# A change to a kernel

A Trainium2 kernel in raw Bass. Each change is traced through the code before it is run; then its result is given, and at the end why.

## The inputs

From the reference program:

~~~python
kernel_name = 'mk_gnn_ffn_d4_gnn_r8_af9ec4'
~~~

The reference program's inputs, by name, type and shape:

~~~text
x: float32 [384, 512]
src: int32 [6144]
dst: int32 [6144]
L0_gnn_Wv: float32 [512, 512]
L0_gnn_bv: float32 [512]
L0_gnn_Ww: float32 [1024, 1024]
L0_gnn_bw: float32 [1024]
L0_gnn_Wa: float32 [128, 1]
L0_gnn_ba: float32 [1]
L0_gnn_gamma: float32 [512]
L0_gnn_beta: float32 [512]
L1_gnn_W0: float32 [512, 512]
L1_gnn_b0: float32 [512]
L1_gnn_W1: float32 [512, 512]
L1_gnn_b1: float32 [512]
L1_gnn_W2: float32 [512, 512]
L1_gnn_b2: float32 [512]
L1_gnn_gn_weight: float32 [512]
L1_gnn_gn_bias: float32 [512]
L1_gnn_gn_mean_scale: float32 [512]
L1_ffn_w_up: float32 [256, 512]
L1_ffn_w_down: float32 [512, 256]
L2_gnn_W: float32 [512, 512]
L2_gnn_b: float32 [512]
L2_ffn_w_gating: float32 [512, 6]
L2_ffn_gamma: float32 [512]
L2_ffn_w1: float32 [6, 512, 256]
L2_ffn_w2: float32 [6, 256, 512]
L3_gnn_W_self: float32 [512, 512]
L3_gnn_W_neigh: float32 [512, 512]
L3_gnn_bias: float32 [512]
L3_gnn_gamma: float32 [512]
L3_gnn_beta: float32 [512]
L3_ffn_gate_w: float32 [64, 512]
L3_ffn_gate_b: float32 [64]
L3_ffn_w1: float32 [64, 512, 256]
L3_ffn_w3: float32 [64, 512, 256]
L3_ffn_w2: float32 [64, 256, 512]
~~~

## The kernel

This version passes the check below. Parts that the changes do not touch are left out, as marked.

~~~python
from contextlib import ExitStack
import concourse.bass as bass
from concourse import mybir
N = 384
D = 512
E = 6144
P = 128
NT = N // P
KD = D // P
ET = E // P
H = 8
HD = D // H
# ... lines 13 to 21 left out
NEG = -3.0e38
NEG_FLOOR = -1.0e37
ROUND = 1.5 * 2.0 ** 23
# ... lines 25 to 30 stand in the diff
TOK = 512
CAP = 64
NOV = 8
# ... lines 34 to 40 left out
f16 = mybir.dt.float16
# ... lines 42 to 50 left out
def build(nc, a, out):
    ctx = ExitStack()
    with ctx:
        def sb(name, cols, dt=f32):
            return ctx.enter_context(nc.sbuf_tensor(name, [P, cols], dt))
        sems = {}
        def S(name):
            if name not in sems:
                sems[name] = ctx.enter_context(nc.semaphore(name))
            return sems[name]
        tab_src = nc.dram_tensor("tab_src", (N, ROW), f32, kind="Internal").ap()
        tab_dst = nc.dram_tensor("tab_dst", (N, ROW), f32, kind="Internal").ap()
        score = nc.dram_tensor("score", (N * N, H), f32, kind="Internal").ap()
        tok_tab = nc.dram_tensor("tok_tab", (TOK, D), f32, kind="Internal").ap()
        slot_tab = nc.dram_tensor("slot_tab", (N * E3, 4), i32, kind="Internal").ap()
        pick_out = nc.dram_tensor("pick_out", (N * K3, D), f32, kind="Internal").ap()
        R1 = sb("R1", 18432)
        R2 = sb("R2", 18688)
        WK = R1[:, 15360:18432]
        x_s = sb("x_s", NT * D)
        late = [sb(f"late{j}", n) for j, n in enumerate((3328, 3200, 3072))]
        cnt_s, cntI_s, wq = late[0][:, 0:NT * N], late[0][:, NT * N:2 * NT * N], late[0][:, 2304:3328].bitcast(bf16)
        rows, dinv_bc, rdeg_bc, w_e = (late[1][:, a_:b_] for a_, b_ in ((0, 2048), (2048, 2432), (2432, 2816), (2816, 3200)))
        xn_s, xT_s = late[2][:, 0:NT * D], late[2][:, NT * D:NT * D + KD * N]
# ... lines 75 to 92 stand in the diff
        rec = sb("rec", NT * K3 * 4, i32)
        sm = sb("sm", 1536)
        smi = sb("smi", 32, u32)
        x3 = x_s[:, :].rearrange("p (t d) -> p t d", t=NT)
        xn3 = xn_s[:, :].rearrange("p (t d) -> p t d", t=NT)
        xT = xT_s[:, :].rearrange("p (k n) -> p k n", k=KD)
# ... lines 99 to 113 stand in the diff
        ga = [r1(10240 + ROW * j, ROW) for j in range(7)] + [R2[:, 12288 + ROW * j:12288 + ROW * j + ROW] for j in range(6)]
        gd = [r1(ROW * j, ROW) for j in range(NGD)]
        mt = [r1(3072 * j, 3072).rearrange("p (n h) -> p n h", h=H) for j in range(NT)]
# ... lines 117 to 130 left out
        V = [R2[:, o:o + H * HV].rearrange("p (h c) -> p h c", c=HV) for o in (B0, B0 + H * HV, B0 + 5120)]
# ... lines 132 to 148 left out
        xg = [R2[:, D * j:D * j + D] for j in range(NXG)]
        xeT = [R2[:, 2048 + D * j:2048 + D * j + D].rearrange("p (k n) -> p k n", k=KD) for j in range(2)]
# ... lines 151 to 159 left out
        b2r, b3r, g3r, be3r = (rows[:, D * j:D * j + D] for j in range(4))
# ... lines 161 to 169 left out
        wg_s = sb("wg_s", KD * E2)
        wg = wg_s[:, :].rearrange("p (k n) -> p k n", k=KD)
        iota_m = sb("iota_m", N, f16)
        tok_w = sb("tok_w", NT * E3 * 4, bf16)
        tok_w4 = tok_w[:, :].rearrange("p (t e c) -> p t e c", t=NT, e=E3)
        over_tw = sb("over_tw", NT * NOV * 4, bf16)
        over_tw4 = over_tw[:, :].rearrange("p (t e c) -> p t e c", t=NT, e=NOV)
        slot_tok = sb("slot_tok", NTILE, i32)
        slot_f = sb("slot_f", 2 * NTILE)
        place1_s = sb("place1", NT * E3)
        place1 = place1_s[:, :].rearrange("p (t e) -> p t e", t=NT)
        over_place = sb("over_place", NT * NOV)
        over_place3 = over_place[:, :].rearrange("p (t e) -> p t e", t=NT)
        over_id = sb("over_id", NOV, i32)
        load_s = sb("load_s", E3)
        tri8 = sb("tri8", G3 * G3)
# ... lines 186 to 194 left out
        pb = [ctx.enter_context(nc.psum_tensor(f"bank{j}", [P, 512], f32)) for j in range(8)]
# ... lines 196 to 205 left out
        def V_(name, n):
            if name not in small:
                small[name] = sm[:, used[0]:used[0] + n]
                used[0] += n
                assert used[0] <= 1536
            return small[name]
# ... lines 212 to 214 left out
        def rest(eng, one_expert, before=None, after=None):
# ... lines 216 to 227 left out
        def _(sp):
            sp.dma_start(x3, xin.rearrange(tiles, p=P)).then_inc(S("x_loaded"), 16)
            sp.dma_start(src_i, srcd.rearrange("(p t) -> p t", p=P)).then_inc(S("edges_loaded"), 16)
            sp.dma_start(dst_i, dstd.rearrange("(p t) -> p t", p=P)).then_inc(S("edges_loaded"), 16)
# ... lines 232 to 237 left out
            for t in range(NT):
                sp.wait_ge(S("src_rows_ready"), 2 * t + 2)
                sp.dma_start(tab_src[P * t:P * t + P, :], ab[t]).then_inc(S("src_rows_stored"), 16)
# ... lines 241 to 246 stand in the diff
            sp.dma_start(wu.rearrange("p (k n) -> p k n", k=KD), a["L1_wu"].rearrange(chunks, p=P)).then_inc(S("bit_w_loaded"), 16)
            sp.dma_start(wd.rearrange("p (k n) -> p k n", k=2), a["L1_wd"].rearrange(chunks, p=P)).then_inc(S("bit_w_loaded"), 16)
            sp.wait_ge(S("consts_ready"), 1)
            spare = tok_tab[0:2 * P, :].rearrange("(p c) (j d) -> p c j d", c=2, d=P)[:, 1]
            sp.dma_start(spare, ident[:, None, :].to_broadcast([P, D // P, P])).then_inc(S("tokens_stored"), 16)
            sp.wait_ge(S("no_token_ready"), 5)
            slots = slot_tab.rearrange("(s p e) c -> s p (e c)", s=NT, p=P)
# ... lines 254 to 261 stand in the diff
            for i in range(1, NT):
                sp.dma_start(mt[i], score[N * P * i:N * P * (i + 1), :].rearrange("(p n) h -> p n h", p=P)).then_inc(S(f"read_back{i}"), 16)
            for j, name in enumerate(("L2_b", "L3_bias", "L3_gamma", "L3_beta")):
                sp.dma_start(rows[:, D * j:D * j + D], a[name].partition_broadcast(P)).then_inc(S("rows_loaded"), 16)
# ... lines 266 to 300 left out
            for e in range(E3, E3 + NOV):
                over_e = sp.value_load(over_id[0:1, e - E3:e - E3 + 1], min_val=0, max_val=E3 - 1)
                sp.wait_ge(S("y_psum"), tile_of(e - NWB) + 1)
                sp.dma_start(wbuf[e % NWB], a["L3_w"][bass.ds(over_e, 1)].rearrange("e p n -> p (e n)")).then_inc(S(f"expert_w{e % NWB}"), 16)
            def load_rest(sp, s, e, nth_):
                sp.wait_ge(S("rest_turn"), nth_)
                sp.dma_start(rest_rec[:, :], slot_tab.rearrange("(s p e) c -> s p e c", s=NT, p=P)[s, :, bass.ds(e, 1), :]).then_inc(S("rest_loaded"), 16)
                sp.dma_start(wbuf[0], a["L3_w"][bass.ds(e, 1)].rearrange("e p n -> p (e n)")).then_inc(S("rest_loaded"), 16)
# ... lines 309 to 314 left out
        def _(pool):
            done = [0]
            def step(ins):
                done[0] += 1
                ins.then_inc(S("pool_step"), 1)
                pool.wait_ge(S("pool_step"), done[0])
            imprecise = dict(allow_small_or_imprecise_dtypes=True)
            step(pool.memset(ident[:, :], 0.0))
# ... lines 323 to 330 stand in the diff
            step(pool.tensor_copy(onesb[:, :], ones[:, :]))
            step(pool.iota(iota_h[:, :], pattern=[[1, N]], base=0, channel_multiplier=0, **imprecise))
            step(pool.iota(iota64[:, :], pattern=[[1, E3]], base=0, channel_multiplier=0, **imprecise))
            step(pool.iota(fall48[:, :], pattern=[[0, 3], [-1, 16]], base=16, channel_multiplier=0, **imprecise))
            step(pool.memset(tri8[:, :], 1.0))
            t8 = tri8[:, :].rearrange("p (g m) -> p g m", g=G3)
            step(pool.affine_select(out=t8, in_=t8, compare_op=ALU.is_gt, fill=0.0, base=0,
                                    pattern=[[1, G3], [-1, G3]], channel_multiplier=0))
# ... lines 339 to 341 left out
            step(pool.memset(rec[:, :], 0))
            step(pool.iota(iota_m[:, 0:P], pattern=[[2, P]], base=-TOK, channel_multiplier=0, **imprecise))
            step(pool.iota(iota_m[:, P:N], pattern=[[1, N - P]], base=-2 * P, channel_multiplier=0, **imprecise))
            for table, n in ((tok_w4, E3), (over_tw4, NOV)):
                step(pool.iota(table[:, 0, :, 0], pattern=[[0, n]], base=-TOK, channel_multiplier=2, **imprecise))
                step(pool.iota(table[:, 1:NT, :, 0], pattern=[[P, NT - 1], [0, n]], base=-2 * P, channel_multiplier=1, **imprecise))
            step(pool.memset(V_("zero", 1), 0.0))
            step(pool.memset(V_("minus_round", 1), -ROUND))
            step(pool.memset(V_("plus_round", 1), ROUND))
            step(pool.iota(rec4[:, 0, :, 0], pattern=[[0, K3]], base=0, channel_multiplier=2))
            step(pool.iota(rec4[:, 1:NT, :, 0], pattern=[[P, NT - 1], [0, K3]], base=2 * P, channel_multiplier=1))
            pool.iota(rec4[:, :, :, 1], pattern=[[P * K3, NT], [1, K3]], base=0, channel_multiplier=K3).then_inc(S("consts_ready"), 1)
            pool.memset(ga[NGF - 1], NEG).then_inc(S("no_token_ready"), 1)
            pool.wait_ge(S("no_token_ready"), 5)
            fill = score.rearrange("n h -> (n h)").rearrange("(q p c) -> q p c", p=P, c=1024)
            for q in range(9):
                pool.dma_start(fill[q], ga[NGF - 1][:, 0:1024]).then_inc(S("score_filled"), 16)
            pool.wait_ge(S("edge_idx_ready"), 1)
            pool.wait_ge(S("src_rows_stored"), 16 * NT)
            def gather_src(t):
                j = t % NGF
                if t == NGF - 1:
                    pool.wait_ge(S("score_filled"), 16 * 9)
# ... lines 365 to 371 stand in the diff
                    pool.wait_ge(S("rows_added"), t - NGD + 1)
                pool.indirect_dma_start(out=gd[j], out_offset=None, in_=tab_dst[:, :],
# ... lines 374 to 396 stand in the diff
                step(pool.memset(xg[j], 0.0))
            pool.wait_ge(S("tokens_stored"), 16 * (NT + 1))
            def gather_tokens(i):
# ... lines 400 to 406 left out
                pool.indirect_dma_start(out=xg[j], out_offset=None, in_=tok_tab[:, :],
                                        in_offset=bass.IndirectOffsetOnAxis(ap=slot_tok[:, i:i + 1], axis=0),
                                        bounds_check=TOK - 1, oob_is_err=False).then_inc(S(f"tokens_gathered{j}"), 16)
# ... lines 410 to 413 left out
            def scatter_records():
                pool.wait_ge(S("slots_filled"), 16 * NT)
                for t in range(NT):
                    pool.wait_ge(S("picks_ready"), t + 1)
                    for k in range(K3):
                        c = t * K3 + k
                        pool.indirect_dma_start(out=slot_tab[:, :], out_offset=bass.IndirectOffsetOnAxis(ap=pick_row[:, c:c + 1], axis=0),
                                                in_=rec4[:, t, k, :], in_offset=None, bounds_check=N * E3 - 1,
                                                oob_is_err=False).then_inc(S("slots_written"), 16)
# ... lines 423 to 425 left out
            def move_rest(pool, s, e, nth_):
                pool.wait_ge(S("rest_loaded"), nth_ * 32)
                hold(0)
                pool.indirect_dma_start(out=xg[0], out_offset=None, in_=tok_tab[:, :],
                                        in_offset=bass.IndirectOffsetOnAxis(ap=rest_rec[:, 0:1], axis=0),
                                        bounds_check=TOK - 1, oob_is_err=False).then_inc(S("rest_gathered"), 16)
# ... lines 432 to 435 left out
        def _(pe):
            def transposes(norm, t, src=xn3):
                pe.wait_ge(S("xn_ready"), nth(norm, t + 1))
                for k in range(KD):
                    last = pe.transpose(pb[t][:, P * k:P * k + P], src[:, t, P * k:P * k + P], ident[:, :])
# ... lines 441 to 446 left out
            def keep_busy(bank, products):
                for _ in range(products):
                    pe.matmul(pb[bank][:, :], onesb[:, :], identb[:, None, :].to_broadcast([P, D // P, P]), start=True, stop=True)
# ... lines 450 to 452 left out
            for t in range(NT):
# ... lines 454 to 456 left out
                for half in range(2):
                    if t:
                        pe.wait_ge(S("src_half_ready"), 2 * (t - 1) + half + 1)
                    project(t, 3 + half, xT, Ww[:, 0:4, D * half:D * half + D]).then_inc(S("src_rows_psum"), 1)
            pe.wait_ge(S("Ww_loaded_dst"), 32)
            for t in range(NT):
                for half in range(2):
# ... lines 464 to 482 stand in the diff
                        pe.wait_ge(S("Wv_loaded"), 64)
                    project(v, 3 + v, xT, Wv).then_inc(S("V_psum"), 1)
                pe.wait_ge(S("onehot_ready"), e + 1)
                for s in range(NT):
                    last = pe.matmul(pb[s][:, 0:N], oh[:, e % 2, 0, P * s:P * s + P], oh[:, e % 2, 1, :],
# ... lines 488 to 494 stand in the diff
            for s in range(NT):
                pe.matmul(pb[7][:, 0:N], ones[:, :], cnt[:, s, :], start=(s == 0), stop=(s == NT - 1))
            pe.wait_ge(S("bit_abs_ready"), 2)
            pe.matmul(pb[6][:, 8:10], ones[:, :], V_("wabs", 2), start=True, stop=True).then_inc(S("deg_neigh_psum"), 1)
            pe.wait_ge(S("V_ready"), NT)
            def transpose_scores(i, c):
                pe.wait_ge(S("shifted_ready"), NT * i + c + 1)
                for half in range(2):
# ... lines 503 to 505 left out
                    for j in range(4):
                        last = pe.transpose(pb[u % 2][:, P * j:P * j + P], mt[i][:, P * c:P * c + P, 4 * half + j], ident[:, :])
                    last.then_inc(S("scoresT_psum"), 1)
            def attend(i, c):
# ... lines 510 to 512 left out
                for h in range(H):
# ... lines 514 to 547 left out
            for t in range(NT):
                for k in range(KD):
                    pe.matmul(pb[3 + t][:, P * k:P * k + P], ident[:, :], x3[:, t, P * k:P * k + P], start=(k == 0), stop=False, skip_group_check=True)
            for k in range(KD):
                pe.wait_ge(S("hT_ready"), 2 * KD + k + 1)
                for t in range(NT):
                    last = pe.matmul(pb[3 + t][:, P * k:P * k + P], xT[:, k, P * t:P * t + P], ident[:, :], start=False, stop=True, skip_group_check=True)
# ... lines 555 to 557 left out
            for t in range(NT):
                pe.wait_ge(S("bitq_ready"), t + 1)
                for k in range(KD):
                    last = pe.transpose(pb[t][:, P * k:P * k + P], xn3[:, t, P * k:P * k + P], ident[:, :])
# ... lines 562 to 571 left out
            for t in range(NT):
                pe.wait_ge(S("bitq_ready"), NT + t + 1)
                for c in range(2):
                    last = pe.transpose(pb[t][:, P * c:P * c + P], hb[:, t, P * c:P * c + P], ident[:, :])
# ... lines 576 to 610 left out
            for t in range(NT):
                last = pe.transpose(pb[6][:, 400 + 8 * t:400 + 8 * t + E2], gT[0:E2, 0, P * t:P * t + P], ident[0:E2, 0:E2])
# ... lines 613 to 695 left out
            def find_part(i, lo, hi, o):
                for e, part in parts(i):
                    for t in range(NT):
                        last = pe.matmul(pb[6][part, o:o + hi - lo], slot_oh[i % NOH][:, t, part], tok_w4[:, t, e, lo:hi], start=(t == 0), stop=(t == NT - 1), tile_position=(0, part.start))
# ... lines 700 to 706 left out
            def transpose_tokens(i):
# ... lines 708 to 710 left out
                for k in range(KD):
                    last = pe.transpose(pb[3][:, P * k:P * k + P], xg[i % NXG][:, P * k:P * k + P], ident[:, :])
# ... lines 713 to 723 left out
            def transpose_hidden(i):
# ... lines 725 to 728 left out
                for c in range(2):
                    last = pe.transpose(pb[6][:, P * c:P * c + P], hmid[i % 2][:, P * c:P * c + P], ident[:, :])
# ... lines 731 to 789 left out
            def multiply_rest(pe, s, e, nth_):
                pe.wait_ge(S("rest_gathered"), nth_ * 16)
                for k in range(KD):
                    last = pe.transpose(pb[3][:, P * k:P * k + P], xg[0][:, P * k:P * k + P], ident[:, :])
# ... lines 794 to 799 left out
                for c in range(2):
                    last = pe.transpose(pb[6][:, P * c:P * c + P], hmid[0][:, P * c:P * c + P], ident[:, :])
# ... lines 802 to 813 left out
        def _(act_):
# ... lines 815 to 836 left out
            for t in range(NT):
                for half in range(2):
                    act_.wait_ge(S("src_rows_psum"), 2 * t + half + 1)
                    act_.activation(ab[t][:, D * half:D * half + D], pb[3 + half][:, :], ACT.Copy).then_inc(S("src_half_ready"), 1)
            for t in range(ET):
                act_.wait_ge(S("prod_ready"), t + 1)
                for h in range(H):
                    own = prod[t % 2][:, P * h:P * h + P]
                    act_.activation(own, own, ACT.Copy, accum_out=w_e3[:, t, h:h + 1]).then_inc(S("heads_summed"), 1)
            for u in range(2 * NT * NT):
                act_.wait_ge(S("scoresT_psum"), u + 1)
                act_.activation(pT[u], pb[u % 2][:, :], ACT.Exp).then_inc(S("probs_ready"), 1)
# ... lines 849 to 861 left out
            for l in range(3):
                act_.wait_ge(S("hw_psum"), NT * l + 2)
                act_.activation(xws[:, 1, :], pb[4][:, :], ACT.Copy, scale=V_("dinv", 3)[:, 1:2]).then_inc(S("hw1_ready"), 1)
                for k in range(KD):
                    act_.wait_ge(S("scaled_ready"), KD * l + k + 1)
                    act_.activation(gT[:, k, :], gT[:, k, :], ACT.Relu, bias=bcol[l][:, k:k + 1],
                                    accum_out=V_("gsum", 4)[:, k:k + 1]).then_inc(S("relu_ready"), 1)
                    act_.wait_ge(S("shift_ready"), KD * l + k + 1)
                    act_.activation(sq_scr[:, :], gT[:, k, :], ACT.Square, bias=V_("nshift", 4)[:, k:k + 1],
                                    accum_out=V_("gsq", 4)[:, k:k + 1]).then_inc(S("square_ready"), 1)
# ... lines 872 to 913 left out
            for t in range(NT):
                act_.activation(V_("ex6", 24)[:, 8 * t:8 * t + E2], V_("raw6", 24)[:, 8 * t:8 * t + E2], ACT.Exp,
                                bias=V_("nm6", 3)[:, t:t + 1], accum_out=V_("es6", 3)[:, t:t + 1]).then_inc(S("ex6_ready"), 1)
# ... lines 917 to 977 left out
        def _(dve):
            issued = [0]
            def go(ins):
                issued[0] += 1
                return ins.then_inc(S("dve_step"), 1)
            def settle():
                dve.wait_ge(S("dve_step"), issued[0])
            def one(ins):
                go(ins)
                settle()
            def bc(ap, shape):
                return ap.to_broadcast(shape)
            ts, tt, stt = dve.tensor_scalar, dve.tensor_tensor, dve.scalar_tensor_tensor
# ... lines 991 to 994 left out
            def roots(ins):
                asked[0] += 1
                ins.then_inc(S("root_asked"), 1)
                settle()
                dve.wait_ge(S("root_ready"), asked[0])
            def settle_but(n):
                dve.wait_ge(S("dve_step"), issued[0] - n)
# ... lines 1002 to 1006 left out
            def add_norm(scr):
                def add(t):
                    settle_but(0)
                    stt(x3[:, t, :], scr[:, t, :], rstd[:, t:t + 1], x3[:, t, :], ALU.mult, ALU.add).then_inc(S("x_ready"), 1)
                return add
            def layernorm(src, dst, norm=None, produce=None, produced=None, part=slice(0, D)):
                for step in range(NT + 2):
                    if step < NT and produce is not None:
                        produce(step)
                    if 1 <= step <= NT:
                        if produced is not None:
                            produced(step - 1)
                        go(dve.bn_stats(st[:, step - 1, :], src[:, step - 1, :]))
                    if step >= 2:
                        settle_but(1 if step <= NT else 0)
                        aggregate(step - 2)
                first_root = asked[0] - NT
                for step in range(NT + 1):
                    t = step - 1
                    if step < NT:
                        dve.wait_ge(S("root_ready"), first_root + step + 1)
                        go(dve.reciprocal(rstd[:, step:step + 1], rstd[:, step:step + 1]))
                    if t >= 0:
                        settle_but(1 if step < NT else 0)
# ... lines 1031 to 1035 left out
                if norm is None:
                    settle()
# ... lines 1038 to 1046 left out
                ts(dst[:, t, :], src[:, t, :], mv[:, t, 0:1], rstd[:, t:t + 1], ALU.subtract, ALU.mult).then_inc(S("xn_ready"), 1)
            dve.wait_ge(S("x_loaded"), 16)
            layernorm(x3, xn3, "1")
# ... lines 1050 to 1065 stand in the diff
            go(ts(waR, war, 1.0 - SLOPE, None, ALU.mult))
            settle()
            heads = "p (h c) -> p h c"
            waL3 = bc(waL[:, None, :], [P, H // 2, P])
            def linear_part(row, half, ready, bias=None):
                own, o = lsc[:, D * half:D * half + D].rearrange(heads, h=H // 2), 2 * D + H // 2 * half
                share = row[:, o:o + H // 2]
                one(tt(own, row[:, D * half:D * half + D].rearrange(heads, h=H // 2), waL3, ALU.mult))
# ... lines 1074 to 1083 left out
            for t in range(NT):
                dve.wait_ge(S("src_rows_stored"), 16 * NT)
                dve.wait_ge(S("Ww_loaded_dst"), 32)
                for half in range(2):
                    dve.wait_ge(S("dst_rows_psum"), 2 * t + half + 1)
# ... lines 1089 to 1096 stand in the diff
            for t in range(ET):
                if t >= 2:
                    dve.wait_ge(S("onehot_used"), t - 1)
# ... lines 1100 to 1122 stand in the diff
                    dve.wait_ge(S("V_psum"), v + 1)
                    go(dve.tensor_copy(V[v][:, :, HD], ones[:, 0:H]))
                    tt(V[v][:, :, 0:HD], pb[3 + v][:, :].rearrange(heads, h=H), bvr.rearrange(heads, h=H), ALU.add).then_inc(S("V_ready"), 1)
                if t == 32:
                    dve.wait_ge(S("bit_w_loaded"), 32)
                    dve.tensor_reduce(wabs[:, 0:1], wu, AX, ALU.add, apply_absolute_value=True).then_inc(S("bit_abs_ready"), 1)
# ... lines 1129 to 1135 stand in the diff
                if t >= 2:
                    dve.wait_ge(S("heads_summed"), H * (t - 1))
                stt(prod[t % 2].rearrange(heads, h=H), ga[j][:, 0:2 * D].rearrange(heads, h=H), 0.0, bc(waR[:, None, :], [P, H, P]),
                    ALU.max, ALU.mult).then_inc(S("prod_ready"), 1)
                if t:
                    add_linear(t - 1)
            add_linear(ET - 1)
            dve.wait_ge(S("onehot_used"), ET)
            for s in range(NT):
                go(dve.tensor_copy(cnt[:, s, :], pb[s][:, 0:N]))
            settle()
            go(dve.tensor_copy(cntI_s[:, :], cnt_s[:, :]))
            outdeg = V_("outdeg", 3)
            go(dve.tensor_reduce(outdeg, cnt, AX, ALU.add))
            settle()
            for s in range(NT):
                go(tt(cntI[:, s, P * s:P * s + P], cntI[:, s, P * s:P * s + P], ident[:, :], ALU.add))
            settle()
            dve.engine_nop().then_inc(S("cnt_ready"), 1)
# ... lines 1155 to 1159 left out
            def row_max(i):
                m = nmax[:, H * i:H * i + H]
# ... lines 1162 to 1171 left out
                one(dve.tensor_reduce(m, half_max[:, 0:192].rearrange("p (n h) -> p h n", h=H), AX, ALU.max))
                one(ts(m, m, NEG_FLOOR, -1.0, ALU.max, ALU.mult))
                for c in range(NT):
                    part = mt[i][:, P * c:P * c + P, :]
                    tt(part, part, bc(m[:, None, :], [P, P, H]), ALU.add).then_inc(S("shifted_ready"), 1)
# ... lines 1177 to 1183 left out
            go(ts(wsc, pb[6][:, 8:10], 1.0 / (D * F1), EPS, ALU.mult, ALU.max))
            settle()
# ... lines 1186 to 1190 left out
            def take_attended(t):
                dve.wait_ge(S("attended_psum"), t + 1)
                own = [pb[2 + 2 * t + j][:, 0:4 * HV].rearrange("p (h c) -> p h c", c=HV) for j in range(2)]
                for j in range(2):
                    go(ts(rs[:, H * t + 4 * j:H * t + 4 * j + 4], own[j][:, :, HD], 1e-30, None, ALU.max))
                settle()
                one(dve.reciprocal(rs[:, H * t:H * t + H], rs[:, H * t:H * t + H]))
                for j in range(2):
                    go(tt(y0[:, t, 256 * j:256 * j + 256].rearrange("p (h c) -> p h c", c=HD), own[j][:, :, 0:HD],
                          bc(rs[:, H * t + 4 * j:H * t + 4 * j + 4, None], [P, 4, HD]), ALU.mult))
                settle()
                ts(ye[:, t, :], y0[:, t, :], 0.0, None, ALU.min).then_inc(S("ymin_ready"), 1)
                go(stt(yr[:, t, :], y0[:, t, :], 0.0, xn3[:, t, :], ALU.max, ALU.add))
            def add_elu(t):
# ... lines 1205 to 1209 left out
                go(stt(yr[:, t, :], y0[:, t, :], mv[:, t, 0:1], g0r, ALU.subtract, ALU.mult))
# ... lines 1211 to 1225 left out
            go(stt(first, xn3[:, :, 64:112], 0.5, bc(fall48[:, None, :], [P, NT, 48]), ALU.is_gt, ALU.mult))
            go(ts(mark, xn3[:, :, 0], 0.5, None, ALU.is_gt))
            go(ts(flags[:, :, 1:3], xn3[:, :, 39:41], 0.5, None, ALU.is_gt))
            go(ts(V_("rstd_1", 3), rstd, 1.0, None, ALU.add))
            settle()
            far = V_("far", 9)
            go(dve.tensor_reduce(far, V_("first", 144).rearrange("p (c i) -> p c i", i=16), AX, ALU.max))
            stt(V_("nmr", 3), mv[:, :, 0], -1.0, rstd, ALU.mult, ALU.mult).then_inc(S("shifter_in_ready"), 1)
            go(tt(both, shl, shr, ALU.mult))
            settle()
# ... lines 1236 to 1239 left out
            settle()
# ... lines 1241 to 1245 left out
            settle()
            go(ts(val, ii[:, :, 1], 4, None, ALU.logical_shift_left))
            go(tt(amp, shl, shr, ALU.add))
            settle()
            go(tt(val, val, ii[:, :, 0], ALU.bitwise_or))
            go(ts(amp, amp, 2.0, None, ALU.mult))
            settle()
            go(tt(left, val, ii[:, :, 2], ALU.logical_shift_left))
            go(tt(right, val, ii[:, :, 2], ALU.logical_shift_right))
            settle()
# ... lines 1256 to 1258 left out
            settle()
            go(dve.tensor_copy(leftf, left))
            go(tt(rightf, rightf, shr, ALU.mult))
            settle()
# ... lines 1263 to 1266 left out
            settle()
# ... lines 1268 to 1270 left out
            settle()
            ones2 = first[:, :, 0:32].rearrange("p t (c i) -> p t c i", i=16)
            one(tt(ones2, bc(iota64[:, None, None, 0:16], [P, NT, 2, 16]), bc(nibs[:, :, :, None], [P, NT, 2, 16]), ALU.is_equal))
            go(tt(first[:, :, 0:32], first[:, :, 0:32], bc(amp[:, :, None], [P, NT, 32]), ALU.mult))
            settle()
# ... lines 1276 to 1284 left out
            def shift(l, k):
                dve.wait_ge(S("relu_ready"), KD * l + k + 1)
                stt(nshift[:, k:k + 1], gsum[:, k:k + 1], -1.0 / N, bcol[5][:, k:k + 1], ALU.mult, ALU.mult).then_inc(S("shift_ready"), 1)
            def graph_norm(l, k):
# ... lines 1289 to 1292 left out
                one(stt(add, nshift[:, k:k + 1], m, bcol[4][:, k:k + 1], ALU.mult, ALU.add))
                ts(xT[:, k, :], gT[:, k, :], m, add, ALU.mult, ALU.add).then_inc(S("hT_ready"), 1)
            one(dve.reciprocal(dinv_bc[:, :], dinv_bc[:, :]))
            def quantise_weights(j, w):
                q, low = wq[:, 1024 * j:1024 * j + 1024], WK[:, 1536:2048].bitcast(bf16)
                go(ts(q, w, half_sc[:, j:j + 1], None, ALU.is_gt))
                one(ts(low, w, half_sc[:, 2 + j:3 + j], None, ALU.is_lt))
                one(tt(q, q, low, ALU.subtract))
                dve.engine_nop().then_inc(S("wq_ready"), 1)
# ... lines 1302 to 1335 left out
            settle()
# ... lines 1337 to 1350 left out
            settle()
# ... lines 1352 to 1361 left out
            def add_bit_linear(t):
                dve.wait_ge(S("bit_psum"), NT + t + 1)
                stt(x3[:, t, :], pb[3 + t][:, :], isc[:, t:t + 1], x3[:, t, :], ALU.mult, ALU.add).then_inc(S("x_ready"), 1)
            layernorm(x3, xn3, "5", add_bit_linear, x_tile_ready(3))
            for t in range(NT):
                dve.wait_ge(S("graph5_psum"), t + 1)
                dve.wait_ge(S("bias5_ready"), t + 1)
                stt(xws[:, t, :], pb[3 + t][:, :], dis[:, t:t + 1], xws[:, t, :], ALU.mult, ALU.add).then_inc(S("hw5_ready"), 1)
# ... lines 1370 to 1388 left out
            dve.engine_nop().then_inc(S("gate6_raw6_ready"), 1)
# ... lines 1390 to 1392 left out
            for t in range(NT):
# ... lines 1394 to 1402 left out
                settle()
                one(ts(gm6[:, 8 * t:8 * t + 8], iota64[:, 0:8], idx[:, t:t + 1], den6[:, t:t + 1], ALU.is_equal, ALU.mult))
            def add_expert6(e, t):
# ... lines 1406 to 1409 left out
                stt(x3[:, t, :], pb[(3, 4, 5, 7)[j % 4]][:, :], gm6[:, 8 * t + e:8 * t + e + 1], x3[:, t, :],
# ... lines 1411 to 1420 left out
            dve.engine_nop().then_inc(S("x_ready"), NT)
# ... lines 1422 to 1426 left out
            for t in range(NT):
# ... lines 1428 to 1431 left out
                go(stt(ye7[:, t, :], y6[:, t, :], mv[:, t, 0:1], g3r, ALU.subtract, ALU.mult))
                dve.wait_ge(S("root_ready"), asked[0])
                one(dve.reciprocal(rstd[:, t:t + 1], rstd[:, t:t + 1]))
                stt(x3[:, t, :], ye7[:, t, :], rstd[:, t:t + 1], x3[:, t, :], ALU.mult, ALU.add).then_inc(S("x_ready"), 1)
# ... lines 1436 to 1440 left out
            one(tt(biased, scores8, bc(gateb[:, None, :], [P, NT, E3]), ALU.add))
# ... lines 1442 to 1444 left out
            settle()
# ... lines 1446 to 1448 left out
            other, own = bc(g3[:, :, None, :], [P, NT, G3, G3]), bc(g3[:, :, :, None], [P, NT, G3, G3])
# ... lines 1450 to 1472 left out
            def onehots(i):
                if i >= NOH:
                    dve.wait_ge(S("slots_psum"), i - NOH + 1)
                for e, part in parts(i):
                    for t in range(NT):
                        if e < E3:
                            ts(slot_oh[i % NOH][:, t, part], iota_h[:, 1:CAP + 1], place1[:, t, e:e + 1], None, ALU.is_equal).then_inc(S("slot_onehot"), 1)
                        else:
                            ts(slot_oh[i % NOH][:, t, part], iota_h[:, CAP + 1:CAP + OVER + 1], over_place3[:, t, e - E3:e - E3 + 1], None, ALU.is_equal).then_inc(S("slot_onehot"), 1)
            def take_slots(i):
                dve.wait_ge(S("slots_psum"), i + 1)
                v = pb[6][:, F3:F3 + 4]
                ts(slot_tok[:, i:i + 1], v[:, 0:1], float(TOK), None, ALU.add).then_inc(S("slot_ready"), 1)
# ... lines 1486 to 1497 left out
            def spread_slots(i):
# ... lines 1499 to 1501 left out
                ts(spread[i % NSM], iota_m[:, :], slot_f[:, 2 * i:2 * i + 1], None, ALU.is_equal).then_inc(S("spread_ready"), 1)
            def split_result(i):
# ... lines 1504 to 1506 left out
                stt(y_left, pb[7][:, :], slot_f[:, 2 * i + 1:2 * i + 2], y_part[i % 2][0], ALU.mult, ALU.subtract).then_inc(S("y_left_ready"), 1)
# ... lines 1508 to 1545 left out
            def take_code(i):
                dve.wait_ge(S("slots_psum"), i)
                ts(slot_tok[:, i:i + 1], pb[6][:, F3:F3 + 1], float(TOK), None, ALU.add).then_inc(S("early_codes"), 1)
                dve.tensor_copy(slot_f[:, 2 * i:2 * i + 1], pb[6][:, F3:F3 + 1]).then_inc(S("early_codes"), 1)
            onehots(1)
            for e, part in parts(0):
                for t in range(NT):
                    ts(first_oh[:, t, part], iota_h[:, 1:CAP + 1], place1[:, t, e:e + 1], None, ALU.is_equal).then_inc(S("first_onehot"), 1)
# ... lines 1554 to 1623 left out
            def gate_rest(dve, s, e, nth_):
# ... lines 1625 to 1627 left out
                ts(rest_code, rest_tok, -float(TOK), None, ALU.add).then_inc(S("rest_named"), 1)
                dve.wait_ge(S("rest_named"), 2 * nth_)
                ts(rest_oh, iota_m[:, :], rest_code, rest_rec[:, 2:3].bitcast(f32), ALU.is_equal, ALU.mult).then_inc(S("rest_spread"), 1)
# ... lines 1631 to 1636 left out
def kernel(x, src, dst, **w):
# ... lines 1638 to 1663 left out
    ins = {k: nc.dram_tensor(k, v.shape, mybir.dt.from_np(v.dtype), kind="ExternalInput").ap() for k, v in arrays.items()}
# ... lines 1665 to 1668 left out
~~~

## The check

Each version is built for the chip and then run in the instruction-level simulator with its race detector on. The run must end, and the outputs must be finite and agree with the reference within bounds. A version can fail by a data race, a semaphore race, a deadlock, NaN or inf, wrong values, a read of memory that it has not written, or a refusal by the build. The simulator fills memory that was never written with NaN and refuses most reads of bytes that still belong to an earlier tile. The race detector takes semaphore waits and drains, with what follows from them, as order. Queue order serves between TensorE's matmuls and transposes, except in the row-tile case below; on another engine it does not order a compute instruction's write after an earlier compute instruction's read, whatever the distance. It also counts as data races, when nothing orders them, two engines on one PSUM bank and 32-partition quadrant, reads included; two matmuls from different row tiles of one tiling mode into one bank and quadrant; and two Pool instructions in which different Q7 cores both read or both write the same 16 partitions, the cores being counted from each operand's start partition. A wait on an engine's compute instruction covers its earlier compute instructions. Most reads of SBUF or PSUM bytes last written under another tensor's name are refused, padding included.

## Change 1, to the kernel above

~~~diff
--- before.py
+++ after.py
@@ -25,6 +25,7 @@
 SLOPE = 0.01
 ROW = 2 * D + H
 NGF = 13
+NEARLY = 9
 NGD = 6
 V_FROM = 4
 NWB = 11
@@ -75,18 +76,15 @@
         cols = sb("cols", 28)
         gateb = sb("gateb", E3)
         ident = sb("ident", P)
-        ident16 = sb("ident16", 2 * P, f16)
         identb = sb("identb", P, bf16)
         onesb = sb("onesb", P, bf16)
-        before_s = sb("before_s", 2 * P)
-        ones, tri = before_s[:, 0:P], before_s[:, P:2 * P]
+        ones = sb("ones", P)
         trib = sb("trib", P, bf16)
         iota_h = sb("iota_h", N, f16)
         iota64 = sb("iota64", E3)
         fall48 = sb("fall48", 48)
         e_i = sb("e_i", 3 * ET, i32)
-        e_f = sb("e_f", 4 * ET)
-        e_h = sb("e_h", 2 * ET, f16)
+        e_f = sb("e_f", 2 * ET)
         slot0 = sb("slot0", E3 * 4, i32)
         rest_rec = sb("rest_rec", 4, i32)
         most = sb("most", 1, i32)
@@ -99,15 +97,13 @@
         cnt = cnt_s[:, :].rearrange("p (t n) -> p t n", t=NT)
         cntI = cntI_s[:, :].rearrange("p (t n) -> p t n", t=NT)
         src_i, dst_i, row_i = (e_i[:, j * ET:(j + 1) * ET] for j in range(3))
-        src_f, dst_f, key_f, dup_f = (e_f[:, j * ET:(j + 1) * ET] for j in range(4))
-        src_h, dst_h = e_h[:, 0:ET], e_h[:, ET:2 * ET]
+        src_f, dst_f = (e_f[:, j * ET:(j + 1) * ET] for j in range(2))
         w_e3 = w_e[:, :].rearrange("p (t h) -> p t h", h=H)
         rec4 = rec[:, :].rearrange("p (t k c) -> p t k c", t=NT, k=K3)
         def r1(o, n, **kw):
             return R1[:, o:o + n]
         Ww = r1(0, 8192).rearrange("p (c n) -> p c n", c=8)
         Wv = r1(8192, 2048).rearrange("p (k n) -> p k n", k=KD)
-        dup_s = R2[:, 1024:1536].bitcast(bf16)
         prod = [R2[:, 1536:2560], r1(ROW * NGD, 1024)]
         lsc = prod[0]
         ab = [R2[:, 2560 + ROW * j:2560 + ROW * j + ROW] for j in range(NT)]
@@ -241,6 +237,7 @@
             for t in range(NT):
                 sp.wait_ge(S("dst_rows_ready"), 2 * t + 2)
                 sp.dma_start(tab_dst[P * t:P * t + P, :], ab[t]).then_inc(S("dst_rows_stored"), 16)
+            sp.wait_ge(S("rows_added"), 3)
             sp.dma_start(Wv, a["L0_Wv"].rearrange(chunks, p=P)).then_inc(S("Wv_loaded"), 16)
             for row, name in ((bvr, "L0_bv"), (g0r, "L0_gamma"), (b0r, "L0_beta")):
                 sp.dma_start(row, a[name].partition_broadcast(P)).then_inc(S("Wv_loaded"), 16)
@@ -254,8 +251,7 @@
             for q in range(NT):
                 sp.dma_start(slots[q], slot0[:, :]).then_inc(S("slots_filled"), 16)
             sp.wait_ge(S("V_ready"), NT)
-            for j in range(2):
-                sp.wait_ge(S(f"scores_stored{j}"), 8 * ET)
+            sp.wait_ge(S("scores_stored"), 16 * ET)
             own = score[0:N * P, :].rearrange("(p n) h -> p n h", p=P)
             sp.dma_start(mt[0][:, 0:N // 2], own[:, 0:N // 2]).then_inc(S("half_back"), 16)
             sp.dma_start(mt[0][:, N // 2:N], own[:, N // 2:N]).then_inc(S("read_back0"), 16)
@@ -323,8 +319,6 @@
             step(pool.affine_select(out=ident[:, :], in_=ident[:, :], compare_op=ALU.not_equal, fill=1.0, base=0,
                                     pattern=[[-1, P]], channel_multiplier=1))
             step(pool.memset(ones[:, :], 1.0))
-            step(pool.affine_select(out=tri[:, :], in_=ones[:, :], compare_op=ALU.is_gt, fill=0.0, base=0,
-                                    pattern=[[-1, P]], channel_multiplier=1))
             step(pool.affine_select(out=trib[:, :], in_=ones[:, :], compare_op=ALU.is_gt, fill=0.0, base=0,
                                     pattern=[[1, P]], channel_multiplier=-1))
             step(pool.tensor_copy(identb[:, :], ident[:, :]))
@@ -365,7 +359,7 @@
                 if t >= NGF:
                     pool.wait_ge(S("rows_added"), t - NGD + 1)
                 pool.indirect_dma_start(out=ga[j], out_offset=None, in_=tab_src[:, :],
-                                        in_offset=bass.IndirectOffsetOnAxis(ap=src_i[:, t:t + 1], axis=0)).then_inc(S("first_src_rows") if t < NGF else S(f"edge_rows{t % NGD}"), 16)
+                                        in_offset=bass.IndirectOffsetOnAxis(ap=src_i[:, t:t + 1], axis=0)).then_inc(S("first_src_rows") if t < NEARLY else S("next_src_rows") if t < NGF else S(f"edge_rows{t % NGD}"), 16)
             def gather_dst(t):
                 j = t % NGD
                 if t >= NGD:
@@ -374,23 +368,24 @@
                                         in_offset=bass.IndirectOffsetOnAxis(ap=dst_i[:, t:t + 1], axis=0)).then_inc(S(f"edge_rows{j}"), 16)
             def scatter_score(t):
                 pool.wait_ge(S("w_ready"), t + 1)
-                if t >= 2:
-                    pool.wait_ge(S(f"scores_stored{t % 2}"), 16 * (t // 2))
                 pool.indirect_dma_start(out=score[:, :], out_offset=bass.IndirectOffsetOnAxis(ap=row_i[:, t:t + 1], axis=0),
                                         in_=w_e3[:, t, :], in_offset=None, bounds_check=N * N - 1,
-                                        oob_is_err=False).then_inc(S(f"scores_stored{t % 2}"), 16)
-            for t in range(NGF):
+                                        oob_is_err=False).then_inc(S("scores_stored"), 16)
+            for t in range(NEARLY):
                 gather_src(t)
             pool.wait_ge(S("dst_rows_stored"), 16 * NT)
             for t in range(4):
                 gather_dst(t)
+            for t in range(NEARLY, NGF):
+                gather_src(t)
             for t in range(ET):
-                if t >= 1:
-                    scatter_score(t - 1)
+                if t >= 2:
+                    scatter_score(t - 2)
                 if t + 4 < ET:
                     gather_dst(t + 4)
                 if NGF <= t + 4 < ET:
                     gather_src(t + 4)
+            scatter_score(ET - 2)
             scatter_score(ET - 1)
             pool.wait_ge(S("x_ready"), NT * 6)
             for j in range(1, NXG):
@@ -464,19 +459,9 @@
                     if t:
                         pe.wait_ge(S("dst_half_ready"), 2 * (t - 1) + half + 1)
                     project(t, (5, 0)[half], xT, Ww[:, 4:8, D * half:D * half + D]).then_inc(S("dst_rows_psum"), 1)
-            pe.wait_ge(S("edge_idx_ready"), 1)
             pe.wait_ge(S("src_half_ready"), 2 * NT)
             pe.wait_ge(S("dst_half_ready"), 2 * NT)
             for e in range(ET):
-                if e % 4 == 0:
-                    g = e // 4
-                    if g >= 2:
-                        pe.wait_ge(S("dup_used"), g)
-                    for j in range(4):
-                        o = pb[6 + g % 2][:, P * j:P * j + P]
-                        pe.matmul(o, src_h[:, e + j:e + j + 1].to_broadcast([P, P]), ident16[:, 0:P], start=True, stop=False)
-                        last = pe.matmul(o, dst_h[:, e + j:e + j + 1].to_broadcast([P, P]), ident16[:, P:2 * P], start=False, stop=True)
-                    last.then_inc(S("key_psum"), 1)
                 if e % 4 == 2 and V_FROM <= e // 4 < V_FROM + NT:
                     v = e // 4 - V_FROM
                     if v == 0:
@@ -488,7 +473,6 @@
                                      start=(e == 0), stop=(e == ET - 1))
                 last.then_inc(S("onehot_used"), 1)
             pe.wait_ge(S("cnt_ready"), 1)
-            pe.wait_ge(S("dup_used"), 12)
             for t in range(NT):
                 for s in range(NT):
                     pe.matmul(pb[6][:, t:t + 1], cnt[:, s, P * t:P * t + P], ones[:, 0:1], start=(s == 0), stop=(s == NT - 1))
@@ -1050,16 +1034,9 @@
             dve.wait_ge(S("edges_loaded"), 32)
             go(dve.tensor_copy(src_f, src_i))
             go(dve.tensor_copy(dst_f, dst_i))
-            go(dve.tensor_copy(src_h, src_i))
-            go(dve.tensor_copy(dst_h, dst_i))
-            settle()
-            one(stt(key_f, src_f, float(N), dst_f, ALU.mult, ALU.add))
+            settle()
+            stt(row_i, src_f, float(N), dst_f, ALU.mult, ALU.add).then_inc(S("edge_idx_ready"), 1)
             dve.wait_ge(S("consts_ready"), 1)
-            go(ts(ident16[:, 0:P], ident[:, :], float(N), None, ALU.mult))
-            dve.tensor_copy(ident16[:, P:2 * P], ident[:, :]).then_inc(S("dve_step"), 1)
-            issued[0] += 1
-            settle()
-            dve.engine_nop().then_inc(S("edge_idx_ready"), 1)
             dve.wait_ge(S("rows0_loaded"), 32)
             waL, waR = V_("waL", P), V_("waR", P)
             go(ts(waL, war, SLOPE, None, ALU.mult))
@@ -1089,8 +1066,7 @@
                     tt(ab[t][:, D * half:D * half + D], pb[(5, 0)[half]][:, :], bwr[:, D * half:D * half + D], ALU.add).then_inc(S("dst_half_ready"), 1)
                     dve.wait_ge(S("dst_half_ready"), 2 * t + half + 1)
                     linear_part(ab[t], half, S("dst_rows_ready"), bar)
-            dup_scr = dup_s
-            wabs, dup0_f = V_("wabs", 2), V_("dup0_f", ET // 4)
+            wabs = V_("wabs", 2)
             def add_linear(t):
                 dve.wait_ge(S("heads_summed"), H * (t + 1))
                 tt(w_e3[:, t, :], w_e3[:, t, :], ga[t % NGF][:, 2 * D:ROW], ALU.add).then_inc(S("w_ready"), 1)
@@ -1100,23 +1076,6 @@
                 go(ts(oh[:, t % 2, 0, :], iota_h[:, :], src_f[:, t:t + 1], None, ALU.is_equal))
                 ts(oh[:, t % 2, 1, :], iota_h[:, :], dst_f[:, t:t + 1], None, ALU.is_equal).then_inc(S("onehot_ready"), 1)
                 settle()
-                if t % 4 == 0:
-                    g = t // 4
-                    dve.wait_ge(S("key_psum"), g + 1)
-                    keys = pb[6 + g % 2]
-                    for j in range(4):
-                        e = t + j
-                        lo = P * (j - 1) if j else 0
-                        go(stt(dup_scr[:, 256 * j:256 * j + P * (j + 1) - lo], keys[:, lo:P * (j + 1)], key_f[:, e:e + 1],
-                               before_s[:, 0:2 * P] if j else tri, ALU.is_equal, ALU.mult, accum_out=dup_f[:, e:e + 1]))
-                    if g:
-                        go(stt(dup_scr[:, P:2 * P], pb[7 - g % 2][:, 3 * P:4 * P], key_f[:, t:t + 1], ones,
-                               ALU.is_equal, ALU.mult, accum_out=dup0_f[:, g:g + 1]))
-                        settle()
-                        go(tt(dup_f[:, t:t + 1], dup_f[:, t:t + 1], dup0_f[:, g:g + 1], ALU.add))
-                    settle()
-                    stt(row_i[:, t:t + 4], dup_f[:, t:t + 4], 262144.0, key_f[:, t:t + 4], ALU.mult, ALU.add).then_inc(S("dup_used"), 1)
-                    dve.wait_ge(S("dup_used"), g + 1)
                 if t % 4 == 3 and V_FROM <= t // 4 < V_FROM + NT:
                     v = t // 4 - V_FROM
                     dve.wait_ge(S("Wv_loaded"), 64)
@@ -1129,7 +1088,9 @@
                     dve.tensor_reduce(wabs[:, 1:2], wd, AX, ALU.add, apply_absolute_value=True).then_inc(S("bit_abs_ready"), 1)
                 j = t % NGF
                 if t == 0:
-                    dve.wait_ge(S("first_src_rows"), 16 * NGF)
+                    dve.wait_ge(S("first_src_rows"), 16 * NEARLY)
+                if t == NEARLY:
+                    dve.wait_ge(S("next_src_rows"), 16 * (NGF - NEARLY))
                 dve.wait_ge(S(f"edge_rows{t % NGD}"), 16 * sum(1 if e < NGF else 2 for e in range(t % NGD, t + 1, NGD)))
                 tt(ga[j], ga[j], gd[t % NGD], ALU.add).then_inc(S("rows_added"), 1)
                 dve.wait_ge(S("rows_added"), t + 1)
~~~

### Trace

1. Hunks, in order.
- a. Adds `NEARLY = 9`.
- b. Removes `ident16`, `before_s`, `tri`, `e_h`; `ones` becomes its own tensor; `e_f` shrinks to 2·ET.
- c. Removes `key_f`, `dup_f`, `src_h`, `dst_h`, `dup_s`.
- d. SP waits `rows_added >= 3` before the `Wv` load.
- e. SP waits on one semaphore, `scores_stored >= 16*ET`, instead of two.
- f. Pool no longer builds `tri`.
- g. Source gathers 9..12 increment the new `next_src_rows`.
- h. `scatter_score` loses its wait on earlier scatters and uses `scores_stored`; gathers 9..12 move after four dst gathers; scatters lag by 2.
- i. PE loses the key matmuls into `pb[6]`, `pb[7]` and the waits on `edge_idx_ready` and `dup_used`.
- j. DVE writes all of `row_i` at once as `src*N + dst` and increments `edge_idx_ready` on that instruction.
- k. DVE loses the duplicate detection block and `dup0_f`.
- l. DVE waits `first_src_rows >= 144` at t=0 and `next_src_rows >= 64` at t=9.

2. What the removed block did. The old index was `dup_f*262144 + key_f`. N·N = 147456, so a marked edge exceeded `bounds_check=N * N - 1` and its write was dropped (`oob_is_err=False`). The comparison covered the same tile (`tri`) and the previous tile (`ones`, or `dup0_f` across groups). The old wait `scores_stored{t % 2} >= 16 * (t // 2)` put scatter t after the completion of t−2, t−4 and so on. Scatter t−2 was itself issued after t−4, and t−1 after t−3 completed, so t−3 had completed before t was issued. Only t−1 could be in flight with t, and its duplicates were masked. No two unordered writes could hit one row of `score`.

3. The scatters after the change. `scatter_score(t)` has one wait, `w_ready >= t + 1`. Pool's other waits in the loop are on `rows_added` and `score_filled`. The only wait on `scores_stored` is SP's, at 768, after the loop.
- Loop trip t=2 issues scatter 0, t=3 scatter 1, t=25 scatter 23, t=47 scatter 45; scatters 46 and 47 follow.
- Does a chain through DVE order them? DVE waits on `edge_rows*`, `first_src_rows` and `next_src_rows`, which are completions of gathers only. The Trainium skill, "DMA: Bandwidth & Descriptors", states that two DMAs through the same engine or queue are not ordered and that the completion semaphore is the order a kernel has. The gathers that DVE waits for before the `w_ready` increment of scatter t were all issued before scatter t−1, so their completion is no wait on that scatter.
- All 48 scatters write `score[:, :]`, with no semaphore order between neighbouring ones.

4. Do two scatters write the same row? There are 6144 edges over 147456 keys. For uniformly drawn edges the expected number of equal pairs is 6144²/2/147456 ≈ 128, and about 47/48 of those lie in different tiles. The input generator is not printed; the old masking code indicates repeated edges occur. A repeated edge gets the same value from both writers, since `w_e3` depends only on the rows of `src` and `dst`, so the values would agree. The check still counts two unordered writes of one DRAM row as a race. About 2 or 3 pairs also fall inside one tile; the same page requires unique indices within one DMA, with one writer's data kept, which here is the same data. With repeats across neighbouring tiles, this is a write-write race on `score`.

5. Scatter against the fill of `score`. `gather_src(12)` waits `score_filled >= 144`. It now runs after the dst gathers but still before the loop, so scatter 0 is issued after the fill. Closed by that wait.

6. `row_i`. `stt(row_i, src_f, N, dst_f)` follows `settle()`, so both copies are complete. The largest key, 147455, is exact in fp32, and the i32 output lies in SBUF under the name `e_i`. Pool waits `edge_idx_ready >= 1` before any gather, which also follows `edges_loaded >= 32`. Ordered.

7. Semaphore counts.
- `first_src_rows`: 9 gathers, 144, waited at the full value.
- `next_src_rows`: gathers 9..12, 64, waited in full at t=9 before `ga[9]` is read.
- `edge_rows{j}`: e<13 counts only the dst gather, as before.
- `scores_stored`: 48·16 = 768, waited only at the full value. No intermediate wait exists.

8. Deadlock? Pool: gathers 0..8, wait `dst_rows_stored`, dst 0..3, src 9..12, with no DVE edge-loop wait. Trip t=2 waits `w_ready >= 1`; DVE issues `add_linear(0)` in its trip 1, needing dst gathers 0 and 1, already issued. Trip t needs DVE trip t−1, which needs gathers issued at pool trip t−5. `gather_dst(6)` at t=2 needs `rows_added >= 1`. SP waits `rows_added >= 3` (DVE trip 2), then loads `Wv`; PE needs `Wv_loaded` at e=18 and DVE at t=19. SP's later work includes `slot0`, `bit_w_loaded` (needed at t=32) and a wait on `no_token_ready >= 5`, which pool passes before its gathers. No cycle shows in the printed lines.

9. `Wv` at R1 8192..10240 lies above `gd` (6·1032 = 6192) and `prod[1]` (6192..7216), and below `ga[0]` at 10240. The added wait only delays the load.

10. Waits lost by PE.
- `edge_idx_ready` protected `src_h`, `dst_h`, `ident16`, all removed. The one-hot matmuls still wait on `onehot_ready`.
- `dup_used >= 12` protected `pb[6]`/`pb[7]` against DVE's key reads, which are gone. The degree matmuls follow `cnt_ready`. Earlier users of those banks, if any, are in left-out lines.
- `wq_ready`, `ones` and `onesb`: `ones` is written by the pool memset under its new name, before `consts_ready`, which DVE still waits on. PE reaches it after `cnt_ready`.

11. DVE neighbours. The removed block held `settle()` calls and the `dup_used` wait. A `settle()` remains after the one-hot pair; it covers the first `ts`, and the second writes a different slice of `oh`, whose rewrite at t+2 follows `onehot_used >= t - 1`. `prod[t % 2]` is still guarded by `heads_summed`. The rewrite of `ga[j]` at t≥13 waits `rows_added >= t - 5`: for t=13 that is 8, issued in DVE trip 7 after `add_linear(0)` in trip 1, and a wait on an instruction covers earlier ones. Closed.

12. Space only shrinks, and no new operand form appears apart from the full-width `row_i` write, so a refusal has no cause in the diff.

13. Weighing. Steps 5 to 12 close on printed waits. The fault that stands is from steps 3 and 4: the scatters into `score` have lost both their mutual waits and the masking of repeated keys, so repeated edges in neighbouring tiles give unordered writes to one row. The values would agree, so wrong values are not expected. The uncertainty lies in whether the inputs repeat edges. The forecast is a data race on `score` between two scatter DMAs.

Verdict before the run: it fails with a data race (chance of passing: 17 in 100).

### Result

The version failed with a data race.

~~~text
RaceCondition: Single-core race (core 0)
WRITE(score) without proper synchronization with prior op WRITE(score) that updates scores_stored to 32, but this WRITE only waited on scores_stored >= 0. Both are SDMA packets (numbered per (queue, engine) ring, over the whole run, in the order their producers registered them): prior is packet #30 on SWDGE queue 0 (qPoolDynamic) engine 8; current is packet #32 on SWDGE queue 0 (qPoolDynamic) engine 8: same ring (engine 8), but no packet from #30 up to (not including) #32 carries DMB or WB, and a bit on the later packet itself orders nothing before it. Remedy: DMB or WB on the earlier packet ( [cut]
Prior Instruction I-583 :  PL DMACopy out=[dt.float32@score_set:[[8, 147456], [1, 8]]] in=[dt.float32@late1_set+2824:[[3200, 128], [1, 8]], dt.int32@e_i_set+97:[[144, 128], [1, 1]], R[Pool_val_147455_581]] queue=qPoolDynamic mode=Copy oob_is_err=False cce_op=AluOpType.bypass single_packet=False ant_dge_precooked=False  update:S[scores_stored]+=16
Current Instruction I-591 :  PL DMACopy out=[dt.float32@score_set:[[8, 147456], [1, 8]]] in=[dt.float32@late1_set+2832:[[3200, 128], [1, 8]], dt.int32@e_i_set+98:[[144, 128], [1, 1]], R[Pool_val_147455_589]] queue=qPoolDynamic mode=Copy oob_is_err=False cce_op=AluOpType.bypass single_packet=False ant_dge_precooked=False  update:S[scores_stored]+=16
~~~

## Trying a fix

Steps 3 and 4 found it. Columns 97 and 98 of `e_i_set` are `row_i` of tiles 1 and 2: scatter 2 (I-591) waits for none of scatter 1 (I-583), whose completion makes 32. Each scatter has to wait for all earlier ones. The remedy text is cut.

~~~diff
--- before.py
+++ after.py
@@ -369,4 +369,6 @@
             def scatter_score(t):
                 pool.wait_ge(S("w_ready"), t + 1)
+                if t:
+                    pool.wait_ge(S("scores_stored"), 16 * t)
                 pool.indirect_dma_start(out=score[:, :], out_offset=bass.IndirectOffsetOnAxis(ap=row_i[:, t:t + 1], axis=0),
                                         in_=w_e3[:, t, :], in_offset=None, bounds_check=N * N - 1,
~~~

Before scatter t exactly t scatters have been issued, so `16 * t` is reached only when all have landed; no later increment can fill the count, and SP still sees 768. The wait depends only on DMAs already issued, so no deadlock arises. The risk is step 4's two or three expected pairs inside one tile: no wait separates writes of one DMA, and the check may count them. Equal values keep the result right. Chance of passing: 70 in 100.

The patched version passed the check.

The pass confirms that a wait on all earlier scatters cures the fault for the check; the patched version was not run on a chip. It gives up the overlap of neighbouring scatters, and with it the part of the change that dropped the wait in `scatter_score`; the lag of 2 stays. Whether the check counts pairs inside one tile stays open: the inputs may hold none. The run shows no other place to mend.

## Why change 1 failed

Two DMAs on one queue, even on one ring, are not ordered write after write; the Trainium skill, "DMA: Bandwidth & Descriptors", leaves the completion semaphore as the order. That two tiles share a row is likely a repeated edge; the message prints no row. Before the change a wait ordered all but neighbouring tiles, and the masking dropped a key repeated there. By the code both writers carry identical values (chip not run).

On a chip. Only the checker objects to this; by the code and the pages no harm to the result on a chip follows (not run).

The trace in hindsight. Step 3 decided it: no wait orders one scatter after its neighbour. Step 4 added the common row, resting on a guess of uniformly drawn edges, since the generator is not printed; the pairs it expects inside one tile brought no report in the patched version. Step 2 holds. Step 3 is wrong that Pool waits on `score_filled` in the loop: that wait is in `gather_src(12)`, which runs before the loop, as step 5 says; nothing in the forecast rests on it. Step 10 lists `wq_ready` among the waits lost by PE, though no hunk touches it, and rested partly on left-out lines. Step 11 gives the count of trip t, `t - 1`, for the rewrite of `oh` at t+2; there the same line waits for t + 1, the count that the rewrite needs, so its conclusion stands. The result names neighbouring tiles, which the masking had protected.

To carry over. When a change removes completion waits or index masking around DMA writes into one tensor, list which pairs can be in flight together and whether they can share bytes; each such pair needs an order, such as a wait on the earlier DMA's full count, or a mask that keeps one of the two off the shared bytes, as the old kernel had for neighbouring tiles.
